# Rescheduling of the pipelined DLRM tower: last lookup evacuation in two pieces, Gram and layer-1 work split on TensorE, and a different PSUM home for part of tile 2's layer 2

A Trainium2 kernel in raw Bass, reviewed for correctness before it was run.

## The reference

~~~python
import numpy as np
import jax
import jax.numpy as jnp
def _softmax(x, axis=-1):
    return jax.nn.softmax(x, axis=axis)
def _gelu(x):
    return jax.nn.gelu(x, approximate=True)
def _silu(x):
    return jax.nn.silu(x)
def _sigmoid(x):
    return jax.nn.sigmoid(x)
def _layernorm(x, axis=-1, eps=1e-05):
    m = jnp.mean(x, axis=axis, keepdims=True)
    v = jnp.var(x, axis=axis, keepdims=True)
    return (x - m) / jnp.sqrt(v + eps)
def _scatter_add(tgt, idx, src, axis=0):
    return tgt.at[idx].add(src)
def _segment_sum(src, seg, n):
    return jax.ops.segment_sum(src, seg, n)
kernel_name = 'mk_dlrm_tower_d1_rec_r8_99ea77'
def setup_inputs(seed: int=0):
    np.random.seed(seed)
    _w = jnp.asarray
    def _rec_inputs():
        import jax
        import jax.numpy as jnp
        _tk = jax.random.key(seed)
        ids = jnp.stack([jax.random.randint(jax.random.fold_in(_tk, 200 + f), (512,), 0, v, jnp.int32) for f, v in enumerate([1250, 12500, 1000, 1000, 1000, 1250, 12500, 125000, 12500, 1000, 1000, 1250, 12500, 12500, 1250, 1250, 1250, 1000, 1000, 1250, 1000, 12500, 1000, 1250, 1250, 1250])], axis=1)
        tbl_0 = 0.05 * jax.random.normal(jax.random.fold_in(_tk, 500 + 0), (1250, 128), jnp.float32)
        tbl_1 = 0.05 * jax.random.normal(jax.random.fold_in(_tk, 500 + 1), (12500, 128), jnp.float32)
        tbl_2 = 0.05 * jax.random.normal(jax.random.fold_in(_tk, 500 + 2), (1000, 128), jnp.float32)
        tbl_3 = 0.05 * jax.random.normal(jax.random.fold_in(_tk, 500 + 3), (1000, 128), jnp.float32)
        tbl_4 = 0.05 * jax.random.normal(jax.random.fold_in(_tk, 500 + 4), (1000, 128), jnp.float32)
        tbl_5 = 0.05 * jax.random.normal(jax.random.fold_in(_tk, 500 + 5), (1250, 128), jnp.float32)
        tbl_6 = 0.05 * jax.random.normal(jax.random.fold_in(_tk, 500 + 6), (12500, 128), jnp.float32)
        tbl_7 = 0.05 * jax.random.normal(jax.random.fold_in(_tk, 500 + 7), (125000, 128), jnp.float32)
        tbl_8 = 0.05 * jax.random.normal(jax.random.fold_in(_tk, 500 + 8), (12500, 128), jnp.float32)
        tbl_9 = 0.05 * jax.random.normal(jax.random.fold_in(_tk, 500 + 9), (1000, 128), jnp.float32)
        tbl_10 = 0.05 * jax.random.normal(jax.random.fold_in(_tk, 500 + 10), (1000, 128), jnp.float32)
        tbl_11 = 0.05 * jax.random.normal(jax.random.fold_in(_tk, 500 + 11), (1250, 128), jnp.float32)
        tbl_12 = 0.05 * jax.random.normal(jax.random.fold_in(_tk, 500 + 12), (12500, 128), jnp.float32)
        tbl_13 = 0.05 * jax.random.normal(jax.random.fold_in(_tk, 500 + 13), (12500, 128), jnp.float32)
        tbl_14 = 0.05 * jax.random.normal(jax.random.fold_in(_tk, 500 + 14), (1250, 128), jnp.float32)
        tbl_15 = 0.05 * jax.random.normal(jax.random.fold_in(_tk, 500 + 15), (1250, 128), jnp.float32)
        tbl_16 = 0.05 * jax.random.normal(jax.random.fold_in(_tk, 500 + 16), (1250, 128), jnp.float32)
        tbl_17 = 0.05 * jax.random.normal(jax.random.fold_in(_tk, 500 + 17), (1000, 128), jnp.float32)
        tbl_18 = 0.05 * jax.random.normal(jax.random.fold_in(_tk, 500 + 18), (1000, 128), jnp.float32)
        tbl_19 = 0.05 * jax.random.normal(jax.random.fold_in(_tk, 500 + 19), (1250, 128), jnp.float32)
        tbl_20 = 0.05 * jax.random.normal(jax.random.fold_in(_tk, 500 + 20), (1000, 128), jnp.float32)
        tbl_21 = 0.05 * jax.random.normal(jax.random.fold_in(_tk, 500 + 21), (12500, 128), jnp.float32)
        tbl_22 = 0.05 * jax.random.normal(jax.random.fold_in(_tk, 500 + 22), (1000, 128), jnp.float32)
        tbl_23 = 0.05 * jax.random.normal(jax.random.fold_in(_tk, 500 + 23), (1250, 128), jnp.float32)
        tbl_24 = 0.05 * jax.random.normal(jax.random.fold_in(_tk, 500 + 24), (1250, 128), jnp.float32)
        tbl_25 = 0.05 * jax.random.normal(jax.random.fold_in(_tk, 500 + 25), (1250, 128), jnp.float32)
        _rk = jax.random.fold_in(_tk, 7)
        r_dense_features = -0.000520686 + 1.00062 * jax.random.normal(jax.random.fold_in(_rk, 101), (512, 128), jnp.float32)
        W_top1 = 0.0405887 * jax.random.normal(jax.random.fold_in(_tk, 801), (607, 512), jnp.float32)
        W_top2 = 0.0441942 * jax.random.normal(jax.random.fold_in(_tk, 802), (512, 256), jnp.float32)
        W_top3 = 0.0625 * jax.random.normal(jax.random.fold_in(_tk, 803), (256, 1), jnp.float32)
        b_top1 = jnp.zeros((512,), jnp.float32)
        b_top2 = jnp.zeros((256,), jnp.float32)
        return (r_dense_features, ids, tbl_0, tbl_1, tbl_2, tbl_3, tbl_4, tbl_5, tbl_6, tbl_7, tbl_8, tbl_9, tbl_10, tbl_11, tbl_12, tbl_13, tbl_14, tbl_15, tbl_16, tbl_17, tbl_18, tbl_19, tbl_20, tbl_21, tbl_22, tbl_23, tbl_24, tbl_25, W_top1, b_top1, W_top2, b_top2, W_top3)
    r_dense_features, ids, tbl_0, tbl_1, tbl_2, tbl_3, tbl_4, tbl_5, tbl_6, tbl_7, tbl_8, tbl_9, tbl_10, tbl_11, tbl_12, tbl_13, tbl_14, tbl_15, tbl_16, tbl_17, tbl_18, tbl_19, tbl_20, tbl_21, tbl_22, tbl_23, tbl_24, tbl_25, W_top1, b_top1, W_top2, b_top2, W_top3 = _rec_inputs()
    def _L0_rec_setup():
        import jax, jax.numpy as jnp
        import numpy as np
        NUM_SPARSE = 26
        EMBED_DIM = 128
        BATCH = 2048
        key = jax.random.key(seed)
        k1, k2 = jax.random.split(key)
        dense_features = jax.random.normal(k1, (BATCH, EMBED_DIM), dtype=jnp.float32)
        sparse_features = jax.random.normal(k2, (BATCH, NUM_SPARSE, EMBED_DIM), dtype=jnp.float32)
        return {'dense_features': dense_features, 'sparse_features': sparse_features}
    _L0_rec_all = _L0_rec_setup()
    _L0_rec_in = {k: v for k, v in _L0_rec_all.items() if k in ()}
    del _L0_rec_all
    return {'r_dense_features': r_dense_features, 'ids': ids, 'tbl_0': tbl_0, 'tbl_1': tbl_1, 'tbl_2': tbl_2, 'tbl_3': tbl_3, 'tbl_4': tbl_4, 'tbl_5': tbl_5, 'tbl_6': tbl_6, 'tbl_7': tbl_7, 'tbl_8': tbl_8, 'tbl_9': tbl_9, 'tbl_10': tbl_10, 'tbl_11': tbl_11, 'tbl_12': tbl_12, 'tbl_13': tbl_13, 'tbl_14': tbl_14, 'tbl_15': tbl_15, 'tbl_16': tbl_16, 'tbl_17': tbl_17, 'tbl_18': tbl_18, 'tbl_19': tbl_19, 'tbl_20': tbl_20, 'tbl_21': tbl_21, 'tbl_22': tbl_22, 'tbl_23': tbl_23, 'tbl_24': tbl_24, 'tbl_25': tbl_25, 'W_top1': W_top1, 'b_top1': b_top1, 'W_top2': W_top2, 'b_top2': b_top2, 'W_top3': W_top3}
def reference(r_dense_features, ids, tbl_0, tbl_1, tbl_2, tbl_3, tbl_4, tbl_5, tbl_6, tbl_7, tbl_8, tbl_9, tbl_10, tbl_11, tbl_12, tbl_13, tbl_14, tbl_15, tbl_16, tbl_17, tbl_18, tbl_19, tbl_20, tbl_21, tbl_22, tbl_23, tbl_24, tbl_25, W_top1, b_top1, W_top2, b_top2, W_top3):
    import jax
    import jax.numpy as jnp
    def _L0_rec_ref(dense_features, sparse_features):
        import jax, jax.numpy as jnp
        import numpy as np
        NUM_SPARSE = 26
        EMBED_DIM = 128
        BATCH = 2048
        F = NUM_SPARSE + 1
        combined = jnp.concatenate([dense_features[:, None, :], sparse_features], axis=1)
        interactions = jnp.einsum('bfd,bgd->bfg', combined, combined)
        iu, ju = jnp.triu_indices(F, k=1)
        interactions_flat = interactions[:, iu, ju]
        return jnp.concatenate([dense_features, interactions_flat], axis=1)
    e = jnp.stack([tbl_0[ids[:, 0]], tbl_1[ids[:, 1]], tbl_2[ids[:, 2]], tbl_3[ids[:, 3]], tbl_4[ids[:, 4]], tbl_5[ids[:, 5]], tbl_6[ids[:, 6]], tbl_7[ids[:, 7]], tbl_8[ids[:, 8]], tbl_9[ids[:, 9]], tbl_10[ids[:, 10]], tbl_11[ids[:, 11]], tbl_12[ids[:, 12]], tbl_13[ids[:, 13]], tbl_14[ids[:, 14]], tbl_15[ids[:, 15]], tbl_16[ids[:, 16]], tbl_17[ids[:, 17]], tbl_18[ids[:, 18]], tbl_19[ids[:, 19]], tbl_20[ids[:, 20]], tbl_21[ids[:, 21]], tbl_22[ids[:, 22]], tbl_23[ids[:, 23]], tbl_24[ids[:, 24]], tbl_25[ids[:, 25]]], axis=1)
    z = _L0_rec_ref(r_dense_features, e)
    z = z.reshape(z.shape[0], -1)
    h = jnp.concatenate([z, r_dense_features], axis=1)
    h = jnp.maximum(h @ W_top1 + b_top1, 0.0)
    h = jnp.maximum(h @ W_top2 + b_top2, 0.0)
    y = h @ W_top3
    return y
_drawn_inputs = setup_inputs
def setup_inputs(seed=0):
    import zlib
    import numpy as np
    out = dict(_drawn_inputs(seed))
    spreads = {'b_top1': (0.0, 0.1), 'b_top2': (0.0, 0.1)}
    factors = {}
    for name, (base, spread) in spreads.items():
        noise = np.random.default_rng([zlib.crc32(name.encode()), seed]).standard_normal(out[name].shape)
        drawn = base * np.exp(spread * noise) if base else spread * noise
        out[name] = jnp.asarray(drawn.astype(out[name].dtype))
    for name, factor in factors.items():
        out[name] = (out[name] * factor).astype(out[name].dtype)
    return out
~~~

## The kernel before

This version passed the check below.

~~~python
import concourse.bass as bass
from concourse import mybir
from contextlib import ExitStack
P = 128
B, D = 512, 128
TABLES = 26
F = TABLES + 1
TILES = B // P
S, Q = 4, 32
BLOCK = 32
PER_DMA = P // BLOCK
BLOCKS = B // BLOCK
R = P // BLOCK
E = Q // R
ONEHOT = [2, 3, 4, 9, 10, 17, 18]
NOH = len(ONEHOT)
OH_ROWS, OH_CHUNKS = 1000, 8
OH_K = OH_ROWS // OH_CHUNKS
GATHERED = [t for t in range(TABLES) if t not in ONEHOT]
NGA = len(GATHERED)
NWIDE = NGA % PER_DMA
SLOTS = [t + 1 for t in ONEHOT] + [0] + [t + 1 for t in GATHERED]
DENSE_SLOT = NOH
DMAS = NGA // PER_DMA
TILE_DMAS = NWIDE + R * DMAS
WIDE_SLOT = DENSE_SLOT + 1
GATHER_SLOT = WIDE_SLOT + NWIDE
PARTS = [(0, DMAS - 1), (DMAS - 1, DMAS)]
ROW_BUFS, WIDE_BUFS = R, 2
FP = 32
G1 = F - 1
PAIRS = F * (F - 1) // 2
PAIR_CHUNKS = 3
PC = PAIRS // PAIR_CHUNKS
H1, H2 = 512, 256
M1, M2 = H1 // P, H2 // P
QB = 4
BANKS = E // QB
WARM_UP = 20
RAW_BUFS, PART_BUFS = 3, 3
OH_BUFS, OH_BUFS_A = 10, 2
ACT_CHUNK = OH_CHUNKS - 1
HALF = OH_CHUNKS // 2
PACK = 5
STARTS = range(1, F - 1, PACK)
def rectangle(a):
    return [(f, g) for g in range(a, min(a + PACK, F)) for f in range(a)]
def diagonal(n):
    return [(a + i, a + i + n) for a in STARTS for i in range(PACK - n)]
PACKED = {}
ORDER = []
for part, members in ([(("rectangle", a), rectangle(a)) for a in (*STARTS, F - 1)]
                      + [(("diagonal", n), diagonal(n)) for n in range(1, PACK)]):
    PACKED[part] = len(ORDER)
    ORDER += members
assert NOH == R + 3
assert len(ORDER) == len(set(ORDER)) == PAIRS
LATE = 14
def tower(nc, ids_gather, ids_oh, dense, tables, gather_tables, w1_dense, w1_pairs, b1, w2, b2, w3, y):
    f32, f32r, i32 = mybir.dt.float32, mybir.dt.float32r, mybir.dt.int32
    ALU, ACT = mybir.AluOpType, mybir.ActivationFunctionType
    with ExitStack() as ctx:
        def sb(name, shape, dt=f32):
            return ctx.enter_context(nc.sbuf_tensor(name, shape, dt))
        def sem(name):
            return ctx.enter_context(nc.semaphore(name))
        ids_sb = sb("ids_sb", [P, TILES + 1, TILE_DMAS], i32)
        index = sb("index", [P, TILES * TILE_DMAS], i32)
        ids_rep = sb("ids_rep", [P, NOH, B], i32)
        dense_sb = sb("dense_sb", [P, TILES, D])
        wide = sb("wide", [P, WIDE_BUFS, NWIDE, D])
        rows = sb("rows", [P, ROW_BUFS, DMAS, D])
        feat = sb("feat", [P, TILES, Q, S, FP])
        ident = sb("ident", [P, P])
        row_no_i = sb("row_no_i", [P, OH_CHUNKS], i32)
        row_no = sb("row_no", [P, OH_CHUNKS])
        minus_row_no = sb("minus_row_no", [P, 1])
        distance = sb("distance", [P, B])
        raw = sb("raw", [P, RAW_BUFS, OH_CHUNKS, D])
        hi = sb("hi", [P, PART_BUFS, OH_CHUNKS, D], f32r)
        lo = sb("lo", [P, PART_BUFS, OH_CHUNKS, D], f32r)
        onehot = sb("onehot", [P, OH_BUFS, B], f32r)
        onehot_a = sb("onehot_a", [P, OH_BUFS_A, B], f32r)
        gram = sb("gram", [P, 2, Q, G1])
        turned = sb("turned", [P, G1, Q])
        packed = sb("packed", [P, PAIRS])
        pairsT = sb("pairsT", [PC, PAIR_CHUNKS, P])
        wd = sb("wd", [P, 2, H1])
        wds = sb("wds", [P, H1])
        wp = sb("wp", [PC, PAIR_CHUNKS, H1])
        w2_sb = sb("w2_sb", [P, M1, H2])
        w3_sb = sb("w3_sb", [P, M2])
        b1_sb = sb("b1_sb", [P, M1])
        b2_sb = sb("b2_sb", [P, M2])
        h1 = sb("h1", [P, M1, P])
        h2 = sb("h2", [P, M2, P])
        y_sb = sb("y_sb", [1, B])
        BANK = 512
        ps = ctx.enter_context(nc.psum_tensor("ps", [P, 8, BANK], f32))
        ps_feat = [ps[:, 0], ps[:, 1]]
        ps_gram = [ps[:, 2:4], ps[:, 4:6]]
        ps_lookup = [ps[:, 4], ps[:, 5]]
        ps_zt = ps[:, 6]
        ps_mlp = ps[:, 7]
        ps_y = [ps_mlp if t != TILES - 2 else ps_gram[0][:, 0] for t in range(TILES)]
        ids_landed, ids_oh_landed = sem("ids_landed"), [sem(f"ids_oh_landed{i}") for i in range(NOH)]
        dense_landed, w1_landed, w23_landed = sem("dense_landed"), sem("w1_landed"), sem("w23_landed")
        raw_landed = [[sem(f"raw_landed{i}_{half}") for half in range(2)] for i in range(RAW_BUFS)]
        rows_landed = [[sem(f"rows_landed{h}_{j}") for j in range(len(PARTS))] for h in range(ROW_BUFS)]
        wide_landed = [sem(f"wide_landed{i}") for i in range(WIDE_BUFS)]
        wide_done, wide_out = sem("wide_done"), sem("wide_out")
        index_ready, dense_done, dense_out = sem("index_ready"), sem("dense_done"), sem("dense_out")
        distance_ready, onehot_ready_a = sem("distance_ready"), sem("onehot_ready_a")
        ident_ready, row_no_made, row_no_ready, pad_ready = (sem("ident_ready"), sem("row_no_made"),
                                                             sem("row_no_ready"), sem("pad_ready"))
        hi_ready, lo_ready, onehot_ready, onehot_used, lookup_out = (
            sem("hi_ready"), sem("lo_ready"), sem("onehot_ready"), sem("onehot_used"), sem("lookup_out"))
        feat_done, feat_out = sem("feat_done"), sem("feat_out")
        gram_done, gram_out_v, gram_out_a = sem("gram_done"), sem("gram_out_v"), sem("gram_out_a")
        turned_ready, packed_v, packed_a = sem("turned_ready"), sem("packed_v"), sem("packed_a")
        zt_done, zt_out, wds_ready = sem("zt_done"), sem("zt_out"), sem("wds_ready")
        h1a_done, h1b_done, h1a_out, h1b_out = sem("h1a_done"), sem("h1b_done"), sem("h1a_out"), sem("h1b_out")
        h2a_done, h2b_done, h2a_out, h2b_out = sem("h2a_done"), sem("h2b_done"), sem("h2a_out"), sem("h2b_out")
        y_done, y_out, y_stored = sem("y_done"), sem("y_out"), sem("y_stored")
        def slot_of_all_rows(slot):
            return feat[:, :, :, :, slot].rearrange("d t (r e) s -> d (t r) s e", e=E)
        def pads(t0, t1):
            return feat[:, t0:t1, :, :, F:FP].rearrange("d t q s f -> d (t q s) f")
        def product_block(r, s, banks):
            products = ps_gram[r % 2][:, :, 0:QB * S * G1].rearrange("p k (i s g) -> p k i s g", s=S, g=G1)
            return products[s * Q:(s + 1) * Q, banks, :, s, :]
        def gram_block(t, r, s, banks):
            return gram[s * Q:(s + 1) * Q, t % 2, r * E:(r + 1) * E, :].rearrange(
                "p (k i) g -> p k i g", i=QB)[:, banks]
        def evacuations(t, r):
            if t * R + r == BLOCKS - 1:
                return [slice(k, k + 1) for k in range(BANKS)]
            return [slice(0, BANKS)]
        block = ctx.enter_context(nc.Block())
        @block.gpsimd
        def _(pool):
            pool.iota(row_no_i[:, :], pattern=[[1, OH_CHUNKS]], base=0,
                      channel_multiplier=OH_CHUNKS).then_inc(row_no_made, 1)
            pool.memset(ident[:, :], 0.0).then_inc(ident_ready, 1)
            pool.wait_ge(ident_ready, 1)
            pool.affine_select(out=ident[:, :], in_=ident[:, :], compare_op=ALU.not_equal, fill=1.0, base=0,
                               pattern=[[-1, P]], channel_multiplier=1).then_inc(ident_ready, 1)
            pool.memset(pads(0, TILES // 2), 0.0).then_inc(pad_ready, 1)
            pool.wait_ge(index_ready, 1)
            def gather(out, t, n):
                return pool.indirect_dma_start(
                    out=out, out_offset=None, in_=gather_tables,
                    in_offset=bass.IndirectOffsetOnAxis(ap=index[:, t * TILE_DMAS + n:t * TILE_DMAS + n + 1], axis=0))
            def gather_tile(t):
                if t >= WIDE_BUFS:
                    pool.wait_ge(wide_done, t - WIDE_BUFS + 1)
                for m in range(NWIDE):
                    gather(wide[:, t % WIDE_BUFS, m, :], t, m).then_inc(wide_landed[t % WIDE_BUFS], 16)
                for slot in range(R):
                    if t:
                        pool.wait_ge(feat_done, (t - 1) * R * len(PARTS) + (slot + 1) * len(PARTS))
                    for j, (a, b) in enumerate(PARTS):
                        for m in range(a, b):
                            gather(rows[:, slot, m, :], t, NWIDE + slot * DMAS + m).then_inc(rows_landed[slot][j], 16)
            for t in range(TILES):
                gather_tile(t)
        @block.sync
        def _(sp):
            sp.dma_start(ids_sb[:, :, :], ids_gather).then_inc(ids_landed, 16)
            def load_ids(i):
                sp.dma_start(ids_rep[:, i, :], ids_oh[i, :].partition_broadcast(P)).then_inc(ids_oh_landed[i], 16)
            def load_table(i):
                src = tables[ONEHOT[i]].rearrange("(p c) d -> p c d", c=OH_CHUNKS)
                for half in range(2):
                    c = half * HALF
                    for a, b in ((0, 112), (112, OH_K)):
                        sp.dma_start(raw[a:b, i % RAW_BUFS, c:c + HALF],
                                     src[a:b, c:c + HALF]).then_inc(raw_landed[i % RAW_BUFS][half], 16)
            load_ids(0)
            load_table(0)
            load_ids(1)
            load_table(1)
            load_ids(2)
            sp.dma_start(dense_sb[:, :, :], dense.rearrange("(t p) d -> p t d", p=P)).then_inc(dense_landed, 16)
            load_table(2)
            for i in range(RAW_BUFS, NOH):
                load_ids(i)
            for i in range(RAW_BUFS, NOH):
                sp.wait_ge(lo_ready, 2 * (i - RAW_BUFS + 1))
                load_table(i)
            sp.dma_start(wd[:, :, :], w1_dense.rearrange("(k p) n -> p k n", p=P)).then_inc(w1_landed, 16)
            sp.dma_start(wp[:, :, :], w1_pairs.rearrange("(k p) n -> p k n", p=PC)).then_inc(w1_landed, 16)
            sp.dma_start(b1_sb[:, :], b1).then_inc(w1_landed, 16)
            sp.dma_start(w2_sb[:, :, :], w2.rearrange("(k p) n -> p k n", p=P)).then_inc(w23_landed, 16)
            sp.dma_start(w3_sb[:, :], w3).then_inc(w23_landed, 16)
            sp.dma_start(b2_sb[:, :], b2).then_inc(w23_landed, 16)
            sp.wait_ge(y_out, TILES)
            sp.dma_start(y.rearrange("b o -> o b"), y_sb[:, :]).then_inc(y_stored, 16)
            sp.wait_ge(y_stored, 16)
        @block.scalar
        def _(act):
            def high_part(i):
                if i >= PART_BUFS:
                    act.wait_ge(onehot_used, OH_CHUNKS * (i - PART_BUFS + 1))
                for half in range(2):
                    c = half * HALF
                    act.wait_ge(raw_landed[i % RAW_BUFS][half], 32 * (i // RAW_BUFS + 1))
                    nc.scalar.activation(hi[0:OH_K, i % PART_BUFS, c:c + HALF], raw[0:OH_K, i % RAW_BUFS, c:c + HALF],
                                         ACT.Copy).then_inc(hi_ready, 1)
            def lookup_evacuate(i):
                act.wait_ge(onehot_used, OH_CHUNKS * (i + 1))
                nc.scalar.activation(
                    slot_of_all_rows(i),
                    ps_lookup[i % 2][:, :].rearrange("d (k s e) -> d k s e", s=S, e=E), ACT.Copy).then_inc(lookup_out, 1)
            def dense_evacuate():
                act.wait_ge(dense_done, 1)
                nc.scalar.activation(
                    slot_of_all_rows(DENSE_SLOT),
                    ps_zt[:, :].rearrange("d (k s e) -> d k s e", s=S, e=E), ACT.Copy).then_inc(dense_out, 1)
            def one_hot(i):
                if i == 0:
                    act.wait_ge(row_no_ready, 2)
                act.wait_ge(ids_oh_landed[i], 16)
                if i >= OH_BUFS_A:
                    act.wait_ge(onehot_used, OH_CHUNKS * (i - OH_BUFS_A + 1))
                if i:
                    act.wait_ge(onehot_ready_a, i)
                nc.scalar.activation(distance[0:OH_K, :], ids_rep[0:OH_K, i], ACT.Abs,
                                     bias=minus_row_no[0:OH_K, :]).then_inc(distance_ready, 1)
                act.wait_ge(distance_ready, i + 1)
                nc.scalar.activation(onehot_a[0:OH_K, i % OH_BUFS_A], distance[0:OH_K, :], ACT.Relu, bias=1.0,
                                     scale=-1.0).then_inc(onehot_ready_a, 1)
            def wide_evacuate(t):
                act.wait_ge(wide_done, t + 1)
                for m in range(NWIDE):
                    last = nc.scalar.activation(
                        slot_of_all_rows(WIDE_SLOT + m)[:, t * R:(t + 1) * R],
                        ps_feat[0][:, m * P:(m + 1) * P].rearrange("d (r s e) -> d r s e", s=S, e=E), ACT.Copy)
                last.then_inc(wide_out, 1)
            def feat_evacuate(k):
                t, r = divmod(k, R)
                for j, (a, b) in enumerate(PARTS):
                    act.wait_ge(feat_done, k * len(PARTS) + j + 1)
                    first = GATHER_SLOT + a * PER_DMA
                    nc.scalar.activation(
                        feat[:, t, r * E:(r + 1) * E, :, first:first + (b - a) * PER_DMA].rearrange("d e s f -> d f s e"),
                        ps_feat[j][:, 0:(b - a) * P].rearrange("d (f s e) -> d f s e", s=S, e=E),
                        ACT.Copy).then_inc(feat_out, 1)
            def gram_evacuate(t, r):
                if t >= 2:
                    act.wait_ge(turned_ready, 2 * (t - 1))
                for banks in evacuations(t, r):
                    act.wait_ge(gram_done, (t * R + r) * BANKS + banks.stop)
                    for s in range(S // 2):
                        last = nc.scalar.activation(gram_block(t, r, s, banks), product_block(r, s, banks), ACT.Copy)
                last.then_inc(gram_out_a, 1)
            def pack(t, starts, last):
                for a in starts:
                    n = min(PACK, F - a)
                    at = PACKED["rectangle", a]
                    step = nc.scalar.activation(packed[:, at:at + n * a].rearrange("p (g f) -> p g f", f=a),
                                                turned[:, a - 1:a - 1 + n, 0:a], ACT.Copy)
                if last:
                    step.then_inc(packed_a, 1)
            def pack_tile(t):
                act.wait_ge(turned_ready, 2 * t + 1)
                if t:
                    act.wait_ge(zt_done, t)
                pack(t, [a for a in (*STARTS, F - 1) if a >= LATE], False)
                act.wait_ge(turned_ready, 2 * t + 2)
                pack(t, [a for a in STARTS if a < LATE], True)
            def h1_first_half(t):
                act.wait_ge(h1a_done, t + 1)
                if t == 0:
                    act.wait_ge(w1_landed, 48)
                for m in range(M1 // 2):
                    last = nc.scalar.activation(h1[:, m, :], ps_mlp[:, m * P:(m + 1) * P], ACT.Relu,
                                                bias=b1_sb[:, m:m + 1])
                last.then_inc(h1a_out, 1)
            def h2_first_half(t):
                act.wait_ge(h2a_done, t + 1)
                if t == 0:
                    act.wait_ge(w23_landed, 48)
                nc.scalar.activation(h2[:, 0, :], ps_mlp[:, 0:P], ACT.Relu, bias=b2_sb[:, 0:1]).then_inc(h2a_out, 1)
            high_part(0)
            one_hot(0)
            high_part(1)
            for i in range(NOH):
                if i + 1 < NOH:
                    one_hot(i + 1)
                if i + 2 < NOH:
                    high_part(i + 2)
                lookup_evacuate(i)
                if i == 0:
                    dense_evacuate()
                elif i == 1:
                    wide_evacuate(0)
                elif i != NOH - 2:
                    feat_evacuate(min(i - 2, R - 1))
            gram_evacuate(0, 0)
            wide_evacuate(1)
            gram_evacuate(0, 1)
            feat_evacuate(R)
            gram_evacuate(0, 2)
            feat_evacuate(R + 1)
            gram_evacuate(0, 3)
            pack_tile(0)
            gram_evacuate(1, 0)
            gram_evacuate(1, 1)
            feat_evacuate(R + 2)
            h1_first_half(0)
            feat_evacuate(R + 3)
            h2_first_half(0)
            wide_evacuate(2)
            gram_evacuate(1, 2)
            feat_evacuate(2 * R)
            feat_evacuate(2 * R + 1)
            gram_evacuate(1, 3)
            pack_tile(1)
            gram_evacuate(2, 0)
            gram_evacuate(2, 1)
            feat_evacuate(2 * R + 2)
            h1_first_half(1)
            feat_evacuate(2 * R + 3)
            h2_first_half(1)
            wide_evacuate(3)
            gram_evacuate(2, 2)
            feat_evacuate(3 * R)
            gram_evacuate(2, 3)
            pack_tile(2)
            feat_evacuate(3 * R + 1)
            gram_evacuate(3, 0)
            gram_evacuate(3, 1)
            h1_first_half(2)
            feat_evacuate(3 * R + 2)
            feat_evacuate(3 * R + 3)
            gram_evacuate(3, 2)
            gram_evacuate(3, 3)
            t = TILES - 1
            pack_tile(t)
            h2_first_half(2)
            h1_first_half(t)
            h2_first_half(t)
        @block.vector
        def _(dve):
            def low_part(i, half):
                dve.wait_ge(hi_ready, 2 * i + half + 1)
                if i >= PART_BUFS:
                    dve.wait_ge(onehot_used, OH_CHUNKS * (i - PART_BUFS + 1))
                c = half * HALF
                nc.vector.tensor_tensor(lo[0:OH_K, i % PART_BUFS, c:c + HALF], raw[0:OH_K, i % RAW_BUFS, c:c + HALF],
                                        hi[0:OH_K, i % PART_BUFS, c:c + HALF].bitcast(f32),
                                        ALU.subtract).then_inc(lo_ready, 1)
            def one_hots(i, c0, c1):
                if c0 == 0:
                    dve.wait_ge(ids_oh_landed[i], 16)
                for c in range(c0, c1):
                    n = i * ACT_CHUNK + c
                    if n >= OH_BUFS:
                        old_i, old_c = divmod(n - OH_BUFS, ACT_CHUNK)
                        dve.wait_ge(onehot_used, old_i * OH_CHUNKS + old_c + 1)
                    nc.vector.tensor_scalar(onehot[0:OH_K, n % OH_BUFS], ids_rep[0:OH_K, i],
                                            row_no[0:OH_K, c:c + 1], None, ALU.is_equal).then_inc(onehot_ready, 1)
            def gram_evacuate(t, r):
                for banks in evacuations(t, r):
                    dve.wait_ge(gram_done, (t * R + r) * BANKS + banks.stop)
                    for s in range(S // 2, S):
                        last = nc.vector.tensor_copy(gram_block(t, r, s, banks), product_block(r, s, banks))
                last.then_inc(gram_out_v, 1)
            def turn(t):
                dve.wait_ge(gram_out_v, (t + 1) * R)
                dve.wait_ge(gram_out_a, (t + 1) * R)
                if t:
                    dve.wait_ge(packed_a, t)
                    dve.wait_ge(packed_v, t)
                for a, b in ((LATE, F), (1, LATE)):
                    nc.vector.transpose(turned[:, a - 1:b - 1, :], gram[:, t % 2, :, a - 1:b - 1]
                                        .rearrange("p q g -> p g q")).then_inc(turned_ready, 1)
            def pack_diagonals(t):
                dve.wait_ge(turned_ready, 2 * t + 2)
                if t:
                    dve.wait_ge(zt_done, t)
                for n in range(1, PACK):
                    at, k = PACKED["diagonal", n], PACK - n
                    last = nc.vector.tensor_copy(
                        packed[:, at:at + k * len(STARTS)].rearrange("p (k i) -> p k i", i=k),
                        bass.AP(tensor=turned, offset=n * Q + 1,
                                ap=[[G1 * Q, P], [PACK * (Q + 1), len(STARTS)], [Q + 1, k]]))
                last.then_inc(packed_v, 1)
            def zt_evacuate(t):
                dve.wait_ge(zt_done, t + 1)
                for a, b in ((0, 1), (1, PAIR_CHUNKS)):
                    nc.vector.tensor_copy(pairsT[:, a:b, :], ps_zt[0:PC, a * P:b * P]
                                          .rearrange("p (c b) -> p c b", b=P)).then_inc(zt_out, 1)
            def h1_second_half(t):
                dve.wait_ge(h1b_done, t + 1)
                for m in range(M1 // 2, M1):
                    k = m - M1 // 2
                    nc.vector.tensor_scalar(h1[:, m, :], ps_zt[:, k * P:(k + 1) * P], b1_sb[:, m:m + 1], 0.0,
                                            ALU.add, ALU.max).then_inc(h1b_out, 1)
            def h2_second_half(t):
                dve.wait_ge(h2b_done, t + 1)
                if t == 0:
                    dve.wait_ge(w23_landed, 48)
                nc.vector.tensor_scalar(h2[:, 1, :], ps_zt[:, 0:P], b2_sb[:, 1:2], 0.0,
                                        ALU.add, ALU.max).then_inc(h2b_out, 1)
            def y_evacuate(t):
                dve.wait_ge(y_done, t + 1)
                nc.vector.tensor_copy(y_sb[0:1, t * P:(t + 1) * P].rearrange("o (r s e) -> o s r e", r=R, s=S),
                                      ps_y[t][0:1, 0:P].rearrange("o (s r e) -> o s r e", s=S, r=R)).then_inc(y_out, 1)
            dve.wait_ge(row_no_made, 1)
            nc.vector.tensor_copy(row_no[:, :], row_no_i[:, :]).then_inc(row_no_ready, 1)
            dve.wait_ge(row_no_ready, 1)
            nc.vector.tensor_scalar(minus_row_no[:, :], row_no[:, ACT_CHUNK:ACT_CHUNK + 1], -1.0, None,
                                    ALU.mult).then_inc(row_no_ready, 1)
            nc.vector.memset(pads(TILES // 2, TILES), 0.0).then_inc(pad_ready, 1)
            dve.wait_ge(ids_landed, 16)
            nc.vector.tensor_tensor(index[:, :].rearrange("p (t m) -> p t m", m=TILE_DMAS), ids_sb[:, 0:TILES, :],
                                    ids_sb[:, TILES:TILES + 1, :].to_broadcast([P, TILES, TILE_DMAS]),
                                    ALU.add).then_inc(index_ready, 1)
            one_hots(0, 0, 3)
            low_part(0, 0)
            one_hots(0, 3, HALF)
            low_part(0, 1)
            one_hots(0, HALF, ACT_CHUNK)
            for i in range(1, NOH):
                one_hots(i, 0, 1)
                low_part(i, 0)
                one_hots(i, 1, HALF)
                low_part(i, 1)
                one_hots(i, HALF, ACT_CHUNK)
            dve.wait_ge(w1_landed, 48)
            nc.vector.tensor_tensor(wds[:, :], wd[:, 0, :], wd[:, 1, :], ALU.add).then_inc(wds_ready, 1)
            for r in range(R):
                gram_evacuate(0, r)
            for t in range(1, TILES - 1):
                turn(t - 1)
                pack_diagonals(t - 1)
                gram_evacuate(t, 0)
                gram_evacuate(t, 1)
                zt_evacuate(t - 1)
                h1_second_half(t - 1)
                h2_second_half(t - 1)
                gram_evacuate(t, 2)
                if t == 1:
                    y_evacuate(0)
                gram_evacuate(t, 3)
            turn(2)
            pack_diagonals(2)
            gram_evacuate(3, 0)
            y_evacuate(1)
            zt_evacuate(2)
            gram_evacuate(3, 1)
            h1_second_half(2)
            gram_evacuate(3, 2)
            gram_evacuate(3, 3)
            turn(3)
            pack_diagonals(3)
            h2_second_half(2)
            zt_evacuate(3)
            y_evacuate(2)
            h1_second_half(TILES - 1)
            h2_second_half(TILES - 1)
            y_evacuate(TILES - 1)
        @block.tensor
        def _(pe):
            def lookup(i):
                if i >= 2:
                    pe.wait_ge(lookup_out, i - 1)
                for c in range(OH_CHUNKS):
                    if c % HALF == 0:
                        pe.wait_ge(hi_ready, 2 * i + c // HALF + 1)
                    if c == ACT_CHUNK:
                        pe.wait_ge(onehot_ready_a, i + 1)
                        matrix = onehot_a[0:OH_K, i % OH_BUFS_A]
                    else:
                        pe.wait_ge(onehot_ready, i * ACT_CHUNK + c + 1)
                        matrix = onehot[0:OH_K, (i * ACT_CHUNK + c) % OH_BUFS]
                    nc.tensor.matmul(ps_lookup[i % 2][:, :], hi[0:OH_K, i % PART_BUFS, c], matrix,
                                     start=(c == 0), stop=False)
                    if c % HALF == 0:
                        pe.wait_ge(lo_ready, 2 * i + c // HALF + 1)
                    last = nc.tensor.matmul(ps_lookup[i % 2][:, :], lo[0:OH_K, i % PART_BUFS, c], matrix,
                                            start=False, stop=(c == OH_CHUNKS - 1))
                    last.then_inc(onehot_used, 1)
            def dense_transpose():
                pe.wait_ge(dense_landed, 16)
                for t in range(TILES):
                    last = nc.tensor.transpose(ps_zt[:, t * P:(t + 1) * P], dense_sb[:, t, :], ident[:, :])
                last.then_inc(dense_done, 1)
            def wide_transpose(t):
                if t:
                    pe.wait_ge(feat_out, (t * R - 1) * len(PARTS) + 1)
                pe.wait_ge(wide_landed[t % WIDE_BUFS], 16 * NWIDE * (t // WIDE_BUFS + 1))
                for m in range(NWIDE):
                    last = nc.tensor.transpose(ps_feat[0][:, m * P:(m + 1) * P], wide[:, t % WIDE_BUFS, m, :],
                                               ident[:, :])
                last.then_inc(wide_done, 1)
            def feat_transpose(k):
                slot, use = k % ROW_BUFS, k // ROW_BUFS
                for j, (a, b) in enumerate(PARTS):
                    if j == 0 and slot == 0:
                        pe.wait_ge(wide_out, use + 1)
                    elif k:
                        pe.wait_ge(feat_out, (k - 1) * len(PARTS) + j + 1)
                    pe.wait_ge(rows_landed[slot][j], 16 * (b - a) * (use + 1))
                    for m in range(a, b):
                        last = nc.tensor.transpose(ps_feat[j][:, (m - a) * P:(m - a + 1) * P], rows[:, slot, m, :],
                                                   ident[:, :])
                    last.then_inc(feat_done, 1)
            def gram_products(t, r):
                pe.wait_ge(feat_out, (t * R + r + 1) * len(PARTS))
                if t * R + r >= 2:
                    pe.wait_ge(gram_out_v, t * R + r - 1)
                    pe.wait_ge(gram_out_a, t * R + r - 1)
                for e in range(E):
                    q = r * E + e
                    bank, i = divmod(e, QB)
                    last = nc.tensor.matmul(ps_gram[r % 2][:, bank, i * S * G1:(i + 1) * S * G1],
                                            feat[:, t, q].rearrange("d s f -> d (s f)"), feat[:, t, q, :, 1:F],
                                            start=True, stop=True)
                    if i == QB - 1:
                        last.then_inc(gram_done, 1)
            def zt_transpose(t):
                pe.wait_ge(packed_v, t + 1)
                pe.wait_ge(packed_a, t + 1)
                if t:
                    pe.wait_ge(h2b_out, t)
                for c in range(PAIR_CHUNKS):
                    last = nc.tensor.transpose(ps_zt[0:PC, c * P:(c + 1) * P], packed[:, c * PC:(c + 1) * PC],
                                               ident[:, :])
                last.then_inc(zt_done, 1)
            def layer1(t):
                if t == 0:
                    pe.wait_ge(wds_ready, 1)
                    pe.wait_ge(w1_landed, 48)
                if t == TILES - 1:
                    pe.wait_ge(h2a_out, t)
                elif t:
                    pe.wait_ge(y_out, t)
                dense_t = feat[:, t, :, :, DENSE_SLOT].rearrange("d q s -> d s q")
                for m in range(M1):
                    half, k = divmod(m, M1 // 2)
                    out = (ps_mlp, ps_zt)[half][:, k * P:(k + 1) * P]
                    nc.tensor.matmul(out, wds[:, m * P:(m + 1) * P], dense_t, start=True, stop=False)
                    for c in range(PAIR_CHUNKS):
                        if m == 0 and c < 2:
                            pe.wait_ge(zt_out, 2 * t + c + 1)
                        last = nc.tensor.matmul(out, wp[:, c, m * P:(m + 1) * P], pairsT[:, c, :],
                                                start=False, stop=(c == PAIR_CHUNKS - 1))
                    if k == M1 // 2 - 1:
                        last.then_inc((h1a_done, h1b_done)[half], 1)
            def layer2(t):
                if t == 0:
                    pe.wait_ge(w23_landed, 48)
                pe.wait_ge(h1a_out, t + 1)
                for m in range(M2):
                    for c in range(M1):
                        if m == 0 and c >= M1 // 2:
                            pe.wait_ge(h1b_out, t * M1 // 2 + c - M1 // 2 + 1)
                        last = nc.tensor.matmul((ps_mlp, ps_zt)[m][:, 0:P], w2_sb[:, c, m * P:(m + 1) * P], h1[:, c, :],
                                                start=(c == 0), stop=(c == M1 - 1))
                    last.then_inc((h2a_done, h2b_done)[m], 1)
            def layer3(t):
                pe.wait_ge(h2a_out, t + 1)
                pe.wait_ge(h2b_out, t + 1)
                for c in range(M2):
                    last = nc.tensor.matmul(ps_y[t][0:1, 0:P], w3_sb[:, c:c + 1], h2[:, c, :],
                                            start=(c == 0), stop=(c == M2 - 1))
                last.then_inc(y_done, 1)
            def warm_up():
                for k in range(WARM_UP):
                    nc.tensor.matmul(ps_zt[:, 0:P], ident[:, :], ident[:, :], start=True, stop=True)
            pe.wait_ge(ident_ready, 2)
            warm_up()
            for i in range(NOH):
                lookup(i)
                if i == 0:
                    dense_transpose()
                elif i == 1:
                    wide_transpose(0)
                elif i != NOH - 2:
                    feat_transpose(min(i - 2, R - 1))
            pe.wait_ge(pad_ready, 2)
            pe.wait_ge(dense_out, 1)
            pe.wait_ge(lookup_out, NOH)
            gram_products(0, 0)
            wide_transpose(1)
            gram_products(0, 1)
            feat_transpose(R)
            gram_products(0, 2)
            feat_transpose(R + 1)
            gram_products(0, 3)
            gram_products(1, 0)
            gram_products(1, 1)
            zt_transpose(0)
            feat_transpose(R + 2)
            layer1(0)
            feat_transpose(R + 3)
            layer2(0)
            wide_transpose(2)
            gram_products(1, 2)
            feat_transpose(2 * R)
            layer3(0)
            feat_transpose(2 * R + 1)
            gram_products(1, 3)
            gram_products(2, 0)
            gram_products(2, 1)
            zt_transpose(1)
            feat_transpose(2 * R + 2)
            layer1(1)
            feat_transpose(2 * R + 3)
            layer2(1)
            wide_transpose(3)
            gram_products(2, 2)
            feat_transpose(3 * R)
            gram_products(2, 3)
            gram_products(3, 0)
            feat_transpose(3 * R + 1)
            layer3(1)
            zt_transpose(2)
            gram_products(3, 1)
            layer1(2)
            feat_transpose(3 * R + 2)
            gram_products(3, 2)
            feat_transpose(3 * R + 3)
            gram_products(3, 3)
            layer2(2)
            t = TILES - 1
            zt_transpose(t)
            layer3(2)
            layer1(t)
            layer2(t)
            layer3(t)
def kernel(**inputs):
    import numpy as _np
    import concourse.bacc as _bacc
    from concourse import mybir as _mybir
    from concourse.bass_utils import run_bass_kernel_spmd as _run
    nc = _bacc.Bacc("TRN2", target_bir_lowering=False, num_devices=1)
    ids = _np.asarray(inputs["ids"])
    w1 = _np.asarray(inputs["W_top1"])
    reference_pair = {}
    for f in range(F):
        for g in range(f + 1, F):
            reference_pair[f, g] = len(reference_pair)
    order = [D + reference_pair[min(SLOTS[f], SLOTS[g]), max(SLOTS[f], SLOTS[g])] for f, g in ORDER]
    by_tile = ids[:, GATHERED].reshape(TILES, P, NGA)
    wide = by_tile[:, :, :NWIDE].transpose(1, 0, 2)
    blocks = (by_tile[:, :, NWIDE:].reshape(TILES, R, BLOCK, DMAS, PER_DMA).transpose(4, 2, 0, 1, 3)
              .reshape(P, TILES, R * DMAS))
    starts = _np.cumsum([0] + [inputs[f"tbl_{i}"].shape[0] for i in GATHERED[:-1]]).astype(_np.int32)
    starts_wide = _np.tile(starts[:NWIDE], (P, 1))
    starts_blocks = _np.tile(_np.repeat(starts[NWIDE:].reshape(DMAS, PER_DMA).T, BLOCK, axis=0), (1, R))
    laid = {
        "ids_gather": _np.concatenate([
            _np.concatenate([wide, blocks], axis=2),
            _np.concatenate([starts_wide, starts_blocks], axis=1)[:, None, :]], axis=1),
        "gather_tables": _np.concatenate([_np.asarray(inputs[f"tbl_{i}"]) for i in GATHERED], axis=0),
        "ids_oh": ids[:, ONEHOT].T,
        "dense": inputs["r_dense_features"],
        **{f"tbl_{i}": inputs[f"tbl_{i}"] for i in ONEHOT},
        "w1_dense": _np.concatenate([w1[0:D], w1[D + PAIRS:]], axis=0),
        "w1_pairs": w1[order],
        "b1": _np.asarray(inputs["b_top1"]).reshape(M1, P).T,
        "w2": inputs["W_top2"],
        "b2": _np.asarray(inputs["b_top2"]).reshape(M2, P).T,
        "w3": _np.asarray(inputs["W_top3"]).reshape(M2, P).T,
    }
    arrays, args = {}, {}
    for name, a in laid.items():
        a = _np.ascontiguousarray(a)
        arrays[f"in_{name}"] = a
        args[name] = nc.dram_tensor(f"in_{name}", a.shape, _mybir.dt.from_np(a.dtype), kind="ExternalInput").ap()
    args["tables"] = {i: args.pop(f"tbl_{i}") for i in ONEHOT}
    out = nc.dram_tensor("y", (B, 1), _mybir.dt.float32, kind="ExternalOutput").ap()
    tower(nc, y=out, **args)
    r = _run(nc, [arrays], core_ids=[0])
    return r.results[0]["y"]
~~~

## The change

The change shortens stalls between TensorE, ScalarE and VectorE. The last table's lookup is evacuated in two pieces, so that tile 0's Gram products start after the first piece. Layer 1 of tile 2 and the Gram products of block (3, 2) are issued in halves around the feature transposes. The second half of tile 2's layer 2 goes to a bank of `ps_gram[0]` instead of `ps_zt`, so that `zt_transpose(3)` needs only layer 1's evacuation, and layer 3 waits for each half of `h2` separately.

~~~diff
--- before.py
+++ after.py
@@ -101,8 +101,9 @@
         ps_gram = [ps[:, 2:4], ps[:, 4:6]]
         ps_lookup = [ps[:, 4], ps[:, 5]]
         ps_zt = ps[:, 6]
         ps_mlp = ps[:, 7]
+        ps_h2b = [ps_zt if t != TILES - 2 else ps_gram[0][:, 1] for t in range(TILES)]
         ps_y = [ps_mlp if t != TILES - 2 else ps_gram[0][:, 0] for t in range(TILES)]
         ids_landed, ids_oh_landed = sem("ids_landed"), [sem(f"ids_oh_landed{i}") for i in range(NOH)]
         dense_landed, w1_landed, w23_landed = sem("dense_landed"), sem("w1_landed"), sem("w23_landed")
         raw_landed = [[sem(f"raw_landed{i}_{half}") for half in range(2)] for i in range(RAW_BUFS)]
@@ -208,11 +209,13 @@
                     nc.scalar.activation(hi[0:OH_K, i % PART_BUFS, c:c + HALF], raw[0:OH_K, i % RAW_BUFS, c:c + HALF],
                                          ACT.Copy).then_inc(hi_ready, 1)
             def lookup_evacuate(i):
                 act.wait_ge(onehot_used, OH_CHUNKS * (i + 1))
-                nc.scalar.activation(
-                    slot_of_all_rows(i),
-                    ps_lookup[i % 2][:, :].rearrange("d (k s e) -> d k s e", s=S, e=E), ACT.Copy).then_inc(lookup_out, 1)
+                for a, b in ((0, R), (R, BLOCKS)) if i == NOH - 1 else ((0, BLOCKS),):
+                    nc.scalar.activation(
+                        slot_of_all_rows(i)[:, a:b],
+                        ps_lookup[i % 2][:, a * BLOCK:b * BLOCK].rearrange("d (k s e) -> d k s e", s=S, e=E),
+                        ACT.Copy).then_inc(lookup_out, 1)
             def dense_evacuate():
                 act.wait_ge(dense_done, 1)
                 nc.scalar.activation(
                     slot_of_all_rows(DENSE_SLOT),
@@ -313,10 +316,10 @@
             h2_first_half(0)
             wide_evacuate(2)
             gram_evacuate(1, 2)
             feat_evacuate(2 * R)
+            gram_evacuate(1, 3)
             feat_evacuate(2 * R + 1)
-            gram_evacuate(1, 3)
             pack_tile(1)
             gram_evacuate(2, 0)
             gram_evacuate(2, 1)
             feat_evacuate(2 * R + 2)
@@ -401,9 +404,9 @@
             def h2_second_half(t):
                 dve.wait_ge(h2b_done, t + 1)
                 if t == 0:
                     dve.wait_ge(w23_landed, 48)
-                nc.vector.tensor_scalar(h2[:, 1, :], ps_zt[:, 0:P], b2_sb[:, 1:2], 0.0,
+                nc.vector.tensor_scalar(h2[:, 1, :], ps_h2b[t][:, 0:P], b2_sb[:, 1:2], 0.0,
                                         ALU.add, ALU.max).then_inc(h2b_out, 1)
             def y_evacuate(t):
                 dve.wait_ge(y_done, t + 1)
                 nc.vector.tensor_copy(y_sb[0:1, t * P:(t + 1) * P].rearrange("o (r s e) -> o s r e", r=R, s=S),
@@ -507,41 +510,42 @@
                     for m in range(a, b):
                         last = nc.tensor.transpose(ps_feat[j][:, (m - a) * P:(m - a + 1) * P], rows[:, slot, m, :],
                                                    ident[:, :])
                     last.then_inc(feat_done, 1)
-            def gram_products(t, r):
+            def gram_products(t, r, banks=range(BANKS)):
                 pe.wait_ge(feat_out, (t * R + r + 1) * len(PARTS))
                 if t * R + r >= 2:
                     pe.wait_ge(gram_out_v, t * R + r - 1)
                     pe.wait_ge(gram_out_a, t * R + r - 1)
                 for e in range(E):
                     q = r * E + e
                     bank, i = divmod(e, QB)
+                    if bank not in banks:
+                        continue
                     last = nc.tensor.matmul(ps_gram[r % 2][:, bank, i * S * G1:(i + 1) * S * G1],
                                             feat[:, t, q].rearrange("d s f -> d (s f)"), feat[:, t, q, :, 1:F],
                                             start=True, stop=True)
                     if i == QB - 1:
                         last.then_inc(gram_done, 1)
             def zt_transpose(t):
                 pe.wait_ge(packed_v, t + 1)
                 pe.wait_ge(packed_a, t + 1)
-                if t:
+                if t == TILES - 1:
+                    pe.wait_ge(h1b_out, t * M1 // 2)
+                elif t:
                     pe.wait_ge(h2b_out, t)
                 for c in range(PAIR_CHUNKS):
                     last = nc.tensor.transpose(ps_zt[0:PC, c * P:(c + 1) * P], packed[:, c * PC:(c + 1) * PC],
                                                ident[:, :])
                 last.then_inc(zt_done, 1)
-            def layer1(t):
-                if t == 0:
-                    pe.wait_ge(wds_ready, 1)
-                    pe.wait_ge(w1_landed, 48)
-                if t == TILES - 1:
-                    pe.wait_ge(h2a_out, t)
-                elif t:
-                    pe.wait_ge(y_out, t)
+            def layer1(t, halves=(0, 1)):
+                if 0 in halves:
+                    layer1_waits(t)
                 dense_t = feat[:, t, :, :, DENSE_SLOT].rearrange("d q s -> d s q")
                 for m in range(M1):
                     half, k = divmod(m, M1 // 2)
+                    if half not in halves:
+                        continue
                     out = (ps_mlp, ps_zt)[half][:, k * P:(k + 1) * P]
                     nc.tensor.matmul(out, wds[:, m * P:(m + 1) * P], dense_t, start=True, stop=False)
                     for c in range(PAIR_CHUNKS):
                         if m == 0 and c < 2:
@@ -549,23 +553,30 @@
                         last = nc.tensor.matmul(out, wp[:, c, m * P:(m + 1) * P], pairsT[:, c, :],
                                                 start=False, stop=(c == PAIR_CHUNKS - 1))
                     if k == M1 // 2 - 1:
                         last.then_inc((h1a_done, h1b_done)[half], 1)
+            def layer1_waits(t):
+                if t == 0:
+                    pe.wait_ge(wds_ready, 1)
+                    pe.wait_ge(w1_landed, 48)
+                if t == TILES - 1:
+                    pe.wait_ge(h2a_out, t)
+                elif t:
+                    pe.wait_ge(y_out, t)
             def layer2(t):
                 if t == 0:
                     pe.wait_ge(w23_landed, 48)
                 pe.wait_ge(h1a_out, t + 1)
                 for m in range(M2):
                     for c in range(M1):
                         if m == 0 and c >= M1 // 2:
                             pe.wait_ge(h1b_out, t * M1 // 2 + c - M1 // 2 + 1)
-                        last = nc.tensor.matmul((ps_mlp, ps_zt)[m][:, 0:P], w2_sb[:, c, m * P:(m + 1) * P], h1[:, c, :],
+                        last = nc.tensor.matmul((ps_mlp, ps_h2b[t])[m][:, 0:P], w2_sb[:, c, m * P:(m + 1) * P], h1[:, c, :],
                                                 start=(c == 0), stop=(c == M1 - 1))
                     last.then_inc((h2a_done, h2b_done)[m], 1)
             def layer3(t):
-                pe.wait_ge(h2a_out, t + 1)
-                pe.wait_ge(h2b_out, t + 1)
                 for c in range(M2):
+                    pe.wait_ge((h2a_out, h2b_out)[c], t + 1)
                     last = nc.tensor.matmul(ps_y[t][0:1, 0:P], w3_sb[:, c:c + 1], h2[:, c, :],
                                             start=(c == 0), stop=(c == M2 - 1))
                 last.then_inc(y_done, 1)
             def warm_up():
@@ -585,8 +596,9 @@
             pe.wait_ge(dense_out, 1)
             pe.wait_ge(lookup_out, NOH)
             gram_products(0, 0)
             wide_transpose(1)
+            pe.wait_ge(lookup_out, NOH + 1)
             gram_products(0, 1)
             feat_transpose(R)
             gram_products(0, 2)
             feat_transpose(R + 1)
@@ -601,10 +613,10 @@
             wide_transpose(2)
             gram_products(1, 2)
             feat_transpose(2 * R)
             layer3(0)
+            gram_products(1, 3)
             feat_transpose(2 * R + 1)
-            gram_products(1, 3)
             gram_products(2, 0)
             gram_products(2, 1)
             zt_transpose(1)
             feat_transpose(2 * R + 2)
@@ -619,12 +631,14 @@
             feat_transpose(3 * R + 1)
             layer3(1)
             zt_transpose(2)
             gram_products(3, 1)
-            layer1(2)
+            layer1(2, halves=[0])
             feat_transpose(3 * R + 2)
-            gram_products(3, 2)
+            layer1(2, halves=[1])
+            gram_products(3, 2, banks=[0])
             feat_transpose(3 * R + 3)
+            gram_products(3, 2, banks=[1])
             gram_products(3, 3)
             layer2(2)
             t = TILES - 1
             zt_transpose(t)
~~~

## The check

The check is the build for the chip, then a run in the instruction-level simulator with its race detector on. The run must end, and the outputs must be finite and agree with the reference within bounds. The ways it can end:

A. it passes
B. a data race: two accesses to the same memory (SBUF, PSUM or DRAM) that nothing orders, a PSUM bank conflict among them
C. a semaphore race: a wait that different increments can meet, or an increment or clear that is not ordered with a wait and can change what the wait sees
D. deadlock or hang: instructions wait on each other for ever, whether the build finds the cycle, the simulator stops, or the run times out
E. NaN or inf turns up in an output or on the way
F. wrong values: finite, but they differ from the reference by more than the check allows
G. a read of memory that was never written or still holds another tile's data, or an access out of bounds
H. the build refuses the kernel: no space, an operand or instruction that the hardware rules do not allow, or a check of the builder such as low-precision accumulation
I. the chip stops the program with an error

## The review, before the run

Bank map: `ps_feat` 0 and 1, `ps_gram[0]` 2 and 3, `ps_gram[1]` 4 and 5 (shared with `ps_lookup`), `ps_zt` 6, `ps_mlp` 7. The new `ps_h2b[2]` is `ps_gram[0][:, 1]`, bank 3.

**Bank 3 around `layer2(2)` (least trust).**
- The last Gram write there is `gram_products(3, 2, banks=[1])`. ScalarE and VectorE read it in `gram_evacuate(3, 2)`, which covers banks 2 and 3 and is the 15th increment of `gram_out_a` and `gram_out_v`.
- TensorE then issues `gram_products(3, 3)` and `layer2(2)`. For m=1, `layer2(2)` writes `ps_h2b[2][:, 0:P]` with `start=True`.
- The waits TensorE has passed by then are:
  - `gram_products(3, 3)` waits for `gram_out_v` and `gram_out_a` at `t * R + r - 1` = 14. That covers `gram_evacuate(3, 1)` only.
  - It also waits for `feat_out` at 32, met by `feat_evacuate(15)`. ScalarE runs that before `gram_evacuate(3, 2)`.
  - `layer2(2)` waits for `h1a_out` at 3, from `h1_first_half(2)`. ScalarE runs that earlier still.
  - It also waits for `h1b_out` at 5 and 6, from `h1_second_half(2)`. VectorE runs that directly before `gram_evacuate(3, 2)`.
- No wait reaches 15, so nothing orders either engine's evacuation before the overwrite.
- The bytes overlap. The evacuation reads columns `i*104 + s*26 + g` of bank 3, and layer 2 writes columns 0 to 127 on all partitions. For s=0, i=0 that is columns 0 to 25 of partitions 0 to 31.
- The sibling reuse, `ps_y[2]` in bank 2, is safe. `layer3(2)` follows `zt_transpose(3)`, whose `packed_v` and `packed_a` waits at 4 imply that all of tile 3's Gram evacuations are done. `layer2(2)` comes before that transpose.
- Simulated timing may let the evacuation finish first, since `gram_products(3, 3)` and the m=0 matmuls lie between. That is luck, not ordering. The Trainium skill's PSUM page says a TensorE write and another engine's read in one bank and quadrant must be kept apart by a semaphore. Waits for `gram_out_v` and `gram_out_a` at 15 before m=1 would close it.

**Split lookup evacuation: safe.** `lookup_out` now reaches 8, all from ScalarE in order. Value 7 means tile 0's columns of the last table are in `feat`, which is what `gram_products(0, 0)` needs. The second piece still reads bank 4, and `pe.wait_ge(lookup_out, NOH + 1)` precedes `gram_products(0, 1)`, the first Gram write to banks 4 and 5. The second piece writes tiles 1 to 3 of `feat`, disjoint from the tile 0 reads. The views give 4 and 12 blocks on both sides.

**Swap of block (1, 3) with feature block 9: safe.** TensorE and ScalarE swap alike. `gram_products(1, 3)` needs `feat_out` 16 and `gram_out` 6, both produced earlier. `feat_transpose(9)` needs `feat_out` 17 and 18 from `feat_evacuate(8)`, before the swapped pair. No cycle.

**Layer 1 halves: safe.** Half 0 takes `y_out` 2 and `zt_out` 5 and 6. Half 1 follows on the same engine, so bank 6 is already evacuated and `pairsT` is loaded. `h1a_done` and `h1b_done` still rise once per tile.

**Gram halves of (3, 2): counts safe.** `gram_done` becomes 29 and then 30, and the evacuations wait for 30. The first half needs `feat_out` 30, which ScalarE supplies after `h1_first_half(2)`, already fed by layer 1's half 0. No deadlock.

**`zt_transpose(3)`: safe.** `h1b_out` at 6 covers both VectorE reads of bank 6 for tile 2, and tile 2's layer 2 no longer uses that bank.

**Layer 3: safe.** Matmul c=0 needs only `h2[:, 0]` and its output bank free. For tiles writing bank 7, `h2a_out` covers that. Matmul c=1 waits for `h2b_out`. Rewrites of `h1` and `h2` still follow their readers through the `done` semaphores.

**Shapes and numerics.** Dtypes, matmul sums and start/stop flags are unchanged. `layer1_waits` is defined before its first call.

Chances: A 4%, B 89%, C 1%, D 1%, E 0.5%, F 3%, G 0.5%, H 0.5%, I 0.5%.

Forecast: B.

## The result

The version failed with a data race.

~~~text
PsumBankConflict: PSUM bank conflict (core 0): PE WRITE(ps) and the earlier Activation READ(ps) both use PSUM bank 3, partitions 0-31, and nothing orders them: the earlier instruction is Activation instruction #136 and engine PE is only synchronized with Activation instructions through #135. Two engines may not access one 2048-byte PSUM bank within the same 32-partition quadrant at the same time, reads included and whether or not their bytes overlap (here partitions 0-31 on Activation and 0-127 on PE): the bank is one single-ported RAM per partition and the hardware does not arbitrate. On trn2 the NEFF runs to completion and NRT reports TRAINIUM_NC_ERROR_TYPE_PSUM_COLLISION (NRT_EXEC_COMPLETED_WITH_ERR, code 1004), a colliding read can return corrupted data and a colliding Activation or DVE write is mostly dropped; measured for every pairing of a PE write, an Activation read or write and a DVE read or write in one block, clean across quadrants and across banks. Order the two with a semaphore wait, or put them on different banks. (neuron-cc's scheduler fences such pairs, in a pass concourse does not run; Tile serializes the accesses to each PSUM bank.)
Prior Instruction I-616 : ACT Activation wait:S[gram_done]>=30 out=[dt.float32@gram_set+1248:[[1664, 32], [1, 208]]] in=[dt.float32@ps_set+1024:[[4096, 32], [512, 2], [104, 4], [1, 26]], 0, 1, 0] func=ActivationFunctionType.Copy 
Current Instruction I-1587 :  PE Matmult out=[dt.float32@ps_set+1536:[[4096, 128], [1, 128]]] in=[dt.float32@h1_set:[[512, 128], [1, 128]], dt.float32@w2_sb_set+128:[[1024, 128], [1, 128]]] start_tensor_calc=True stop_tensor_calc=False tile_size=(128, 128) tile_position=(0, 0) 
~~~

## The repair

A later version passed the same check. Against the failing version:

~~~diff
--- before.py
+++ after.py
@@ -566,6 +566,9 @@
                 if t == 0:
                     pe.wait_ge(w23_landed, 48)
                 pe.wait_ge(h1a_out, t + 1)
+                if t == TILES - 2:
+                    pe.wait_ge(gram_out_v, BLOCKS - 1)
+                    pe.wait_ge(gram_out_a, BLOCKS - 1)
                 for m in range(M2):
                     for c in range(M1):
                         if m == 0 and c >= M1 // 2:
~~~

## Why

**Cause.** The change adds `ps_h2b = [ps_zt if t != TILES - 2 else ps_gram[0][:, 1] for t in range(TILES)]`. The m=1 half of tile 2's layer 2 therefore leaves bank 6 for bank 3, which is `ps_gram[0][:, 1]`. The waits in `layer2` were left as they stood. They protected bank 6 through VectorE's `h1b_out`, and they say nothing about the Gram evacuations that read bank 3.

**Reading the tool's message.**
- The earlier instruction waits for `gram_done` at 30. In `gram_evacuate` the value is `(t * R + r) * BANKS + banks.stop`, so `(4t + r) * 2 + 2 = 30` and the block is number 14, which is t=3, r=2.
- Its output offset agrees. `gram_set+1248` is 832 for the odd buffer plus 2 × 208 for r=2. Its 32 partitions from 0 make it s=0.
- Its input starts at `ps_set+1024`, bank 2, and steps 512 over two banks. It therefore reads bank 3 as well.
- The current instruction writes `ps_set+1536`, which is bank 3. Its weights at `w2_sb_set+128` are m=1, c=0, and its `h1_set` input is c=0. Only t=2 sends m=1 to that bank, so this is the first m=1 matmul of `layer2(2)`.

**Missing order.** TensorE issues `gram_products(3, 2, banks=[1])`, then `gram_products(3, 3)`, then `layer2(2)`.
- `gram_products(3, 3)` waits for `gram_out_v` and `gram_out_a` at 15 − 1 = 14, which covers block (3, 1). Block (3, 2) is increment 15.
- Its `feat_out` wait at 32 is met by `feat_evacuate(3 * R + 3)`, which ScalarE runs just before `gram_evacuate(3, 2)`. That fits the message, where TensorE is synchronized through #135 and the conflicting read is #136.
- `h1a_out` at 3 comes from still earlier on ScalarE.
- `h1b_out` at 5 and 6 come from `h1_second_half(2)`, which VectorE runs just before its own `gram_evacuate(3, 2)`. VectorE's reads of bank 3 were thus equally unordered. The tool stopped at the ScalarE pair and did not report them.

**Why its neighbours are safe.** `ps_y` for tile 2 sits in bank 2, but `layer3(2)` follows `zt_transpose(3)`. That transpose waits for `packed_v` and `packed_a` at 4, after all of tile 3's Gram evacuations. `layer2(2)` comes before that transpose and inherits none of this.

**Repair.** Three lines were added to `layer2`, and all of them belong to the cure. For `t == TILES - 2` TensorE waits for `gram_out_v` and `gram_out_a` at `BLOCKS - 1` = 15. Each count is raised by the last copy of block (3, 2) on its engine, so both engines have finished reading bank 3 before the write. This is a real order, not a silenced check.

The waits cannot close a cycle. Both evacuations need `gram_done` at 30, which TensorE has already issued, and VectorE's preceding `h1_second_half(2)` needs layer 1 work that is also already issued.

The waits stand before the m loop, so they also hold back the m=0 matmuls, which write bank 7 and do not need them. Placing them just before m=1 should suffice (not run).

The repaired version keeps every other part of the change and passed. The split lookup evacuation, the layer 1 and Gram halves, the swapped blocks and the per-half layer 3 waits therefore did not have to change.

**Not settled.** The message does not show whether the two accesses overlapped in simulated time, nor what the output would have been. No run of a version with only one of the two waits is shown.

## On a chip

Yes, whenever the two accesses meet: by the Trainium skill's PSUM page, a TensorE write and a ScalarE or VectorE read in one bank and 32-partition quadrant are not arbitrated, the read can return wrong data, and the run ends with status 1004, though near the edge of the overlap a read can be wrong without that error. If the write came wholly before the read, the code shows that columns 0 to 127 of bank 3, part of tile 3's Gram products, would already be overwritten. Nothing shown tells how often the timing on a chip would bring either about.

## The review in hindsight

The review was right, in letter and in place. The deciding step was listing the latest waits TensorE has passed before the m=1 matmul of `layer2(2)` and the last ScalarE or VectorE instruction each one covers. That gave "No wait reaches 15, so nothing orders either engine's evacuation before the overwrite." The tool's pair, #135 against #136, is the same gap seen from ScalarE.

It also set the new bank 3 reuse beside the older bank 2 reuse and showed why one is ordered through `packed_v` and `packed_a` and the other is not. It refused to count the work lying in between as ordering: "That is luck, not ordering."

The cure it proposed, waits for both counts at 15, is the one the repair uses, only placed before m=1 instead of before the whole loop. No real flaw shows in the parts it called safe, since the repaired version keeps them and passed.

## What to carry to other kernels

A double-buffered pipeline's own wait usually covers the block two before the one being issued, so a borrower that arrives early needs a count that reaches the last block in the borrowed buffer, here one higher. Judge two borrowers of one buffer separately, because an order that one inherits from a preceding instruction may be absent for the other if it is issued earlier.
